# A change to a kernel

A Trainium2 kernel in raw Bass. Each change is traced through the code before it is run; then its result is given, and at the end why.

## The inputs

From the reference program:

~~~python
kernel_name = 'mk_cond_resid_d4_seqx_r4_8c1319'
~~~

The reference program's inputs, by name, type and shape:

~~~text
x: float32 [4, 512, 512]
fside_BxSx1_0: float32 [4, 512, 1]
cond_2048: float32 [4, 512]
L1_cond_W_emb: float32 [512, 1024]
L1_cond_b_emb: float32 [1024]
L1_cond_g_norm: float32 [512]
L1_cond_W_qkv: float32 [512, 1536]
L1_cond_g_q: float32 [32]
L1_cond_g_k: float32 [32]
L1_cond_W_out: float32 [512, 512]
L2_cond_W_ih: float32 [512, 1536]
L2_cond_W_hh: float32 [512, 1536]
L2_cond_b_ih: float32 [1536]
L2_cond_b_hh: float32 [1536]
L3_cond_ada_w: float32 [512, 3072]
L3_cond_ada_b: float32 [3072]
L3_cond_qkv_w: float32 [512, 6144]
L3_cond_qkv_b: float32 [6144]
L3_cond_out_w: float32 [2048, 512]
L3_cond_out_b: float32 [512]
L3_cond_ffn_w1: float32 [512, 2048]
L3_cond_ffn_b1: float32 [2048]
L3_cond_ffn_w2: float32 [2048, 512]
L3_cond_ffn_b2: float32 [512]
~~~

## The kernel

This version passes the check below. Parts that the changes do not touch are left out, as marked.

~~~python
from contextlib import ExitStack
import concourse.bass as bass
from concourse import mybir
F32 = mybir.dt.float32
F16 = mybir.dt.float16
I32 = mybir.dt.int32
I16 = mybir.dt.int16
U16 = mybir.dt.uint16
ALU = mybir.AluOpType
ACT = mybir.ActivationFunctionType
AX = mybir.AxisListType
P = 128
B, T, D = 4, 512, 512
TT = T // P
NT = B * TT
KD = D // P
TOPK = 5120
DIT_H, DIT_DH = 16, 128
INNER = DIT_H * DIT_DH
MLP = 4 * D
DIT_EPS = 1e-6
SCALE1, SHIFT1, SCALE2, SHIFT2 = range(4)
class Mem:
    def __init__(self, nc, ctx, phase=""):
        self.nc, self.ctx, self.phase = nc, ctx, phase
        self.sems = []
    def sb(self, name, shape, dt=F32):
        return self.ctx.enter_context(self.nc.sbuf_tensor(self.phase + name, shape, dt))
    def ps(self, name, shape, dt=F32):
        return self.ctx.enter_context(self.nc.psum_tensor(self.phase + name, shape, dt))
    def sem(self, name):
        if not self.sems:
            self.ctx.callback(self.clear)
        self.sems.append(self.nc.alloc_semaphore(name=self.phase + name))
        return self.sems[-1]
    def clear(self):
        self.nc.clear_and_free_semaphores(self.sems)
        self.nc.all_engine_barrier()
def at(i, n=1):
    return bass.ds(i, n)
class SplitBeside:
    SLOTS, WIDE = 2, 1536
    def __init__(self, m, jobs):
        self.pieces = []
        for src, hi, lo, scale in jobs:
# ... lines 46 to 49 left out
        self.stage = m.sb("split_stage", [P, self.SLOTS, self.WIDE])
        self.loaded = [m.sem(f"split_loaded_{s}") for s in range(self.SLOTS)]
        self.scaled, self.lo_done = m.sem("split_scaled"), m.sem("split_lo_done")
# ... lines 53 to 55 left out
        for j, (src, _, _, _) in enumerate(self.pieces):
# ... lines 57 to 59 left out
    def scalar(self, act):
        for j, (_, hi, _, scale) in enumerate(self.pieces):
            act.wait_ge(self.loaded[j % self.SLOTS], 16 * (j // self.SLOTS + 1))
            act.activation(hi, self.slot(j), ACT.Copy, scale=scale)
            act.activation(self.slot(j), self.slot(j), ACT.Copy, scale=scale).then_inc(self.scaled, 1)
    def pool(self, pool):
# ... lines 66 to 81 stand in the diff
        nmax = m.sb("nmax", [P, NT])
        rsum = m.sb("rsum", [P, NT])
# ... lines 84 to 96 left out
        before = m.sb("before", [P, NT])
        low = m.sb("low", [P, B])
        pair_of = [slice(0, 2), slice(2, 4)]
        part = [m.ps(f"part{g}", [P, 2]) for g in range(2)]
        total = [m.ps(f"total{g}", [P, 2]) for g in range(2)]
# ... lines 102 to 111 stand in the diff
        exp_done = m.sem("exp_done")
# ... lines 113 to 121 left out
        ties_counted = m.sem("ties_counted")
# ... lines 123 to 130 stand in the diff
            sp.dma_start(X[:], x_in.rearrange("b (t p) d -> p (b t) d", p=P)).then_inc(x_loaded, 16)
            sp.dma_start(fs[:], side).then_inc(side_loaded, 16)
            sp.dma_start(embt[:], cond.rearrange("(o b) d -> o b d", o=1).broadcast_to([P, B, D])).then_inc(side_loaded, 16)
# ... lines 134 to 142 stand in the diff
            act.wait_ge(max_ready, 1)
            with act.Fori(0, NT) as n:
                act.activation(adj[:, at(n), :], X[:, at(n), :], ACT.Exp, bias=nmax[:, at(n)],
# ... lines 146 to 160 stand in the diff
        BITS = 16
        @block.tensor
        def _(pe):
# ... lines 164 to 201 left out
            for f in range(2 * KD):
                for k in range(KD):
# ... lines 204 to 209 stand in the diff
            def step(ins):
                ins.then_inc(dv, 1)
                n_dv[0] += 1
                dve.wait_ge(dv, n_dv[0])
# ... lines 214 to 225 left out
            with dve.Fori(0, B) as b:
                for t in range(TT):
                    a = adj[:, at(b * TT + t), :].rearrange("p o d -> p (o d)")
                    dve.scalar_tensor_tensor(out=a, in0=a, scalar=rscale[:, at(b * TT + t)],
# ... lines 230 to 239 stand in the diff
                base, decided = half * (BITS + 1), half * BITS
# ... lines 241 to 285 left out
                if half == 0:
                    dve.memset(cand[:], 32768.0)
                    for b in range(B):
                        ins = dve.scalar_tensor_tensor(out=lo[:, b, :], in0=hi[:, b, :], scalar=found[:, 0, b:b + 1],
                                                       in1=lo[:, b, :], op0=ALU.is_equal, op1=ALU.mult)
# ... lines 291 to 297 stand in the diff
            dve.tensor_scalar(emb_scale[:, 0:KD], g_norm[:], XS, None, ALU.mult).then_inc(emb_params, 2)
            step(dve.tensor_copy(halves[:], found[:]))
            step(dve.tensor_scalar(halves[:, 0, :], halves[:, 0, :], 16, None, ALU.logical_shift_left))
            step(dve.tensor_tensor(tkey[:], halves[:, 0, :], halves[:, 1, :], ALU.bitwise_or))
# ... lines 302 to 308 stand in the diff
                    dve.tensor_scalar(eq[:, at(n), :], adj[:, at(n), :], thrf[:, at(b)], None,
                                      ALU.is_equal, ALU.add, accum_out=ties[:, at(n)]).then_inc(ties_counted, 1)
# ... lines 311 to 313 left out
            with dve.Fori(0, B) as b:
                for t in range(TT):
# ... lines 316 to 325 left out
                                             op0=ALU.is_le, op1=ALU.mult).then_inc(dv, 1)
# ... lines 327 to 332 stand in the diff
def flat(v):
    return v.rearrange("p o d -> p (o d)")
def products(pe, out, left, right, start, stop):
    (lh, ll), (rh, rl) = left, right
    pe.matmul(out, lh, rh, start=start, stop=False)
# ... lines 338 to 344 stand in the diff
        for a in range(src.shape[1]):
# ... lines 346 to 348 left out
    SLOTS = 3
    with ExitStack() as ctx:
        m = Mem(nc, ctx, name)
        stage = m.sb("w_stage", [P, SLOTS, WIDE])
        loaded = [m.sem(f"w_loaded_{s}") for s in range(SLOTS)]
        hi_done, lo_done = m.sem("w_hi_done"), m.sem("w_lo_done")
        block = ctx.enter_context(nc.Block())
        @block.sync
        def _(sp):
            for j, (src, _, _, w, _) in enumerate(pieces):
                if j >= SLOTS:
                    sp.wait_ge(lo_done, j - SLOTS + 1)
                sp.dma_start(stage[:, j % SLOTS, 0:w], src).then_inc(loaded[j % SLOTS], 16)
        @block.scalar
        def _(act):
            for j, (_, hi, _, w, scale) in enumerate(pieces):
                act.wait_ge(loaded[j % SLOTS], 16 * (j // SLOTS + 1))
                act.activation(hi, stage[:, j % SLOTS, 0:w], ACT.Copy, scale=scale).then_inc(hi_done, 1)
        @block.vector
        def _(dve):
            for j, (_, hi, lo, w, scale) in enumerate(pieces):
                dve.wait_ge(hi_done, j + 1)
                dve.scalar_tensor_tensor(out=lo, in0=stage[:, j % SLOTS, 0:w], scalar=scale, in1=hi, op0=ALU.mult,
                                         op1=ALU.subtract).then_inc(lo_done, 1)
class Heads:
    CREDIT = 2
    def __init__(self, m, S, PT, O, ident, scores, values, out, scale, lag=2):
        self.S, self.PT, self.O, self.ident = S, PT, O, ident
        self.scores, self.values, self.out, self.scale = scores, values, out, scale
        self.lag, self.slots = lag, 2 if lag == 2 else 4
        self.prob = m.sb("prob", [P, 2, D])
        self.turned = m.sb("turned", [P, self.slots, 2, TT, P], F16)
# ... lines 381 to 422 left out
        bias = self.nmax if self.scale == 1.0 else self.nbias
# ... lines 424 to 452 left out
    def run(self, eng, heads, first_unit, current, turn, done, beside=None, turn_lag=1, done_lag=None, tail=1,
            before=None):
# ... lines 455 to 476 left out
        for more in range(self.lag):
# ... lines 478 to 480 left out
class GroupedHeads(Heads):
    GROUP = 4
    def __init__(self, m, S, PT, O, ident, scores, values, out):
        super().__init__(m, S, PT, None, ident, scores, values, out, 1.0, lag=3)
# ... lines 485 to 499 left out
        bank, j = self.place(h, t)
# ... lines 501 to 511 left out
        half, j = self.place(h, t)
# ... lines 513 to 522 left out
        half, g = (h // self.GROUP) % 2, h // self.GROUP
# ... lines 524 to 532 left out
    def run(self, heads, first_unit, current, turn, done, beside, turn_lag=1, done_lag=3):
        end = heads * TT
        for i in range(end + done_lag):
# ... lines 536 to 539 left out
            if turn_lag <= i < end + turn_lag:
# ... lines 541 to 547 stand in the diff
    with ExitStack() as ctx:
# ... lines 549 to 551 left out
        gg = m.sb("gg", [P, 1, DH])
# ... lines 553 to 566 stand in the diff
        oh, ol = m.sb("attended_hi", [P, KD, T], F16), m.sb("attended_lo", [P, KD, T], F16)
        bank = [m.ps(f"bank{i}", [P, D]) for i in range(6)]
# ... lines 569 to 581 left out
        yl_ready = m.sem("yl_ready")
# ... lines 583 to 617 left out
        block = ctx.enter_context(nc.Block())
        @block.sync
        def _(sp):
            for j, g in enumerate(("L1_cond_g_q", "L1_cond_g_k")):
                sp.dma_start(g_qk[:, j, :], a[g].rearrange("(o d) -> o d", o=1).broadcast_to([P, DH]))\
                  .then_inc(cond_loaded, 16)
            store.sync(sp)
        @block.gpsimd
        def _(pool):
            hs.credits(pool)
            pool.sem_inc(xT_ready, 1)
            pool.wait_ge(rstd_ready, 1)
            def norm_rows(b):
                pool.wait_ge(xT_ready, b * KD + 1)
                for t in range(TT):
                    n = b * TT + t
                    pool.tensor_tensor(xn[:, t, :], X[:, n, :], rstd[:, n:n + 1].broadcast_to([P, D]), ALU.mult)\
                        .then_inc(xn_ready, 1)
            norm_rows(0)
            pool.wait_ge(rstd_ready, 2)
            for b in range(B):
                pool.wait_ge(lo4_done, (b + 1) * TT * 2)
                if b + 1 < B:
                    norm_rows(b + 1)
                store.pool(pool, b)
# ... lines 643 to 876 left out
HS = 64.0
# ... lines 878 to 890 stand in the diff
# ... lines 891 to 894 left out
        hi_done, lo_done = m.sem("gi_hi_done"), m.sem("gi_lo_done")
        block = ctx.enter_context(nc.Block())
        out_bank = bank[4:8]
        gi_rz, gi_n = gi
# ... lines 899 to 901 left out
        def _(sp):
            sp.dma_start(bias[:, 0:G], a["b_ih_columns"]).then_inc(bias_loaded, 16)
            sp.dma_start(bias[:, G:2 * G], a["b_hh_columns"]).then_inc(bias_loaded, 16)
        @block.gpsimd
        def _(pool):
            with pool.Fori(0, B) as b:
                for t in range(TT):
                    pool.wait_ge(x_turned, b * KD)
                    pool.tensor_copy(x32[:, t, :], flat(X[:, at(b * TT + t), :])).then_inc(x_copied, 1)
        @block.tensor
        def _(pe):
            with pe.Fori(0, B) as b:
                pe.wait_ge(x_copied, (b + 1) * TT)
                pe.wait_ge(xl_ready, b * KD)
                for k in range(KD):
                    for t in range(TT):
                        mm = pe.transpose(bank[k][:, t * P:(t + 1) * P], x32[:, t, k * P:(k + 1) * P],
                                          const["ident"][:])
                    mm.then_inc(x_turned, 1)
                pe.wait_ge(xl_ready, (b + 1) * KD)
                for g in range(G):
                    pe.wait_ge(out_taken, b * G + g + 1)
                    for k in range(KD):
                        mm = products(pe, out_bank[g % 4][:],
                                      (w_ih[0][:, k, g * P:(g + 1) * P], w_ih[1][:, k, g * P:(g + 1) * P]),
                                      (xh[:, k, :], xl[:, k, :]), k == 0, k == KD - 1)
                    mm.then_inc(sum_ready, 1)
# ... lines 929 to 966 left out
class WeightStore:
    WIDE = 512
    SLOTS = 2
    def __init__(self, nc, a):
        def scratch(name, shape):
            return nc.dram_tensor(name, shape, F16, kind="Internal").ap()
# ... lines 973 to 977 left out
        rows = lambda w: w.rearrange("(k p) n -> p k n", p=P)
        qkv = rows(a["L3_cond_qkv_w"])
        W = self.WIDE
        self.pieces = []
        wide = W // (KD * DIT_DH)
# ... lines 983 to 998 left out
        self.given = m.sb("given_w", [P, self.SLOTS, self.WIDE])
        self.parts = m.sb("parts_w", [P, self.SLOTS, 2 * self.WIDE], F16)
        self.loaded = [m.sem(f"piece_loaded_{s}") for s in range(self.SLOTS)]
        self.stored = [m.sem(f"piece_stored_{s}") for s in range(self.SLOTS)]
        self.scaled, self.hi_done, self.lo_done = m.sem("piece_scaled"), m.sem("piece_hi"), m.sem("piece_lo")
# ... lines 1004 to 1011 left out
        S = self.SLOTS
        for j in range(S):
            self.load(sp, j)
        for j, (_, dst, by_head) in enumerate(self.pieces):
# ... lines 1016 to 1025 left out
    def pool(self, pool, quarter):
        S = self.SLOTS
        n = len(self.pieces) // 4
        for j in range(quarter * n, (quarter + 1) * n):
# ... lines 1030 to 1044 left out
            for n, (hi, lo, src) in enumerate(pairs):
                pool.tensor_copy(hi, src).then_inc(self.hi_done, 1)
            self.parts_begun += len(pairs)
            pool.wait_ge(self.hi_done, self.parts_begun)
# ... lines 1049 to 1055 stand in the diff
    R_GATE, Z_GATE, N_GATE = range(3)
    first, second = range(HALF), range(HALF, KD)
    with ExitStack() as ctx:
        m = Mem(nc, ctx, "gru_")
        gi_rz, gi_n = gi
# ... lines 1061 to 1065 left out
        NOW = 2
# ... lines 1067 to 1078 left out
        turned = [ra_bank, rb_bank]
# ... lines 1080 to 1089 left out
        now_loaded = [m.sem(f"gi_now_loaded_{v}") for v in range(2)]
        now_taken = [m.sem(f"gi_now_taken_{v}") for v in range(2)]
# ... lines 1092 to 1097 stand in the diff
            sp.dma_start(b_hh[:], a["b_hh_columns"]).then_inc(start_loaded, 16)
            for v in range(2):
                sp.dma_start(gi_now[v][:], gi_rz[:, v * NOW:(v + 1) * NOW]).then_inc(now_loaded[v], 16)
            with sp.Fori(0, T // (2 * NOW) - 1) as n:
                for v in range(2):
# ... lines 1103 to 1113 stand in the diff
                return pe.matmul(bank[:, 0:HALF * 2 * B], scaled_ident[:],
# ... lines 1115 to 1138 left out
            with pe.Fori(0, T // (2 * NOW)) as n:
                for s in range(2 * NOW):
# ... lines 1141 to 1180 left out
                    low(nb, N_GATE, second, second, par)
# ... lines 1182 to 1190 stand in the diff
                        mm = pe.transpose(turned[w % 2][:, f * P:(f + 1) * P], hist[:, f, b, t * P:(t + 1) * P],
# ... lines 1192 to 1225 left out
        def _(dve):
# ... lines 1227 to 1255 left out
            with dve.Fori(0, T // 2) as pair:
                for par in range(2):
# ... lines 1258 to 1291 left out
                    dve.wait_ge(state_b, i + 2)
# ... lines 1293 to 1385 stand in the diff
        A = big[:, :, 0:D]
        xn = big[:, :, D:2 * D]
        y32 = big[:, :, 2 * D:3 * D]
        V = m.sb("V", [P, 2, TT, INNER], F16)
# ... lines 1390 to 1396 stand in the diff
        gates = m.sb("gates", [P, 2, D])
        rows = m.sb("bias_rows", [P, 2, D])
        gb = m.sb("gated_bias", [P, 2, D])
# ... lines 1400 to 1405 stand in the diff
        stats2 = m.sb("stats2", [P, TT, 6])
        mv2 = m.sb("mv2", [P, TT, 2])
        rstd2 = m.sb("rstd2", [P, TT])
        bank = [m.ps(f"bank{i}", [P, D]) for i in range(8)]
        work = bank[4:8]
# ... lines 1411 to 1416 stand in the diff
         hh_ready, hl_ready, mlp_sum, mlp_gated, out_ready, stored,
# ... lines 1418 to 1437 left out
        columns = lambda v, t: v[:, :, t * P:(t + 1) * P]
        x_rows = x_in.rearrange("b (t p) d -> p b t d", p=P)
        o_rows = out.rearrange("b (t p) d -> p b t d", p=P)
        flat_head = lambda v: v.rearrange("p o a e k n -> p (o a) e k n")
        block = ctx.enter_context(nc.Block())
        @block.sync
# ... lines 1444 to 1454 stand in the diff
                sp.wait_ge(stored, b * (16 * TT))
                sp.dma_start(gates[:], gates_dram[at(b), :, :].broadcast_to([P, 2, D])).then_inc(gates_loaded, 16)
# ... lines 1457 to 1464 stand in the diff
# ... lines 1465 to 1473 left out
# ... lines 1474 to 1479 stand in the diff
# ... lines 1480 to 1485 left out
        def _(pool):
            hs.credits(pool)
            pool.sem_inc(att_gated, 2)
            pool.sem_inc(mlp_gated, 2)
# ... lines 1490 to 1496 stand in the diff
                pool.tensor_tensor(gb_rest[:], gb[:, 1, :], gb[:, 0, :], ALU.subtract).then_inc(gated, 1)
                pool.wait_ge(x_loaded, (b + 1) * 16)
# ... lines 1499 to 1502 left out
                for t in range(TT):
                    pool.tensor_tensor(X[:, t, :], A[:, t, :], X[:, t, :], ALU.add).then_inc(x_again, 1)
                    pool.wait_ge(x_again, (b * TT + t) * 2 + 1)
# ... lines 1506 to 1512 stand in the diff
                    for t in range(TT):
# ... lines 1514 to 1520 stand in the diff
                    pe.wait_ge(mlp_gated, b * TT + 2)
                    pe.wait_ge(yl_ready, (b + 1) * KD)
# ... lines 1523 to 1627 left out
# ... lines 1628 to 1634 stand in the diff
                act.activation(rstd[:], mv[:, :, 1], ACT.Sqrt).then_inc(root_done, 1)
                for k in range(KD):
# ... lines 1637 to 1642 stand in the diff
# ... lines 1643 to 1694 left out
# ... lines 1695 to 1703 stand in the diff
                    dve.bn_stats(stats[:, t, :], given[:, t, :]).then_inc(stats_ready, 1)
# ... lines 1705 to 1716 left out
            def modulated_rows(n):
                for k in range(KD):
                    dve.wait_ge(rows_turned, n * KD + k + 1)
                    dve.tensor_scalar(y32[:, k, :], bank[k][:], mod[:, SCALE1, k, at(n)], mod[:, SHIFT1, k, at(n)],
                                      ALU.mult, ALU.add).then_inc(y_ready, 1)
# ... lines 1722 to 1729 stand in the diff
# ... lines 1730 to 1815 left out
def program(nc, a, out):
    rows = lambda w: w.rearrange("(k p) n -> p k n", p=P)
# ... lines 1818 to 1824 stand in the diff
        m = Mem(nc, ctx)
        const = {
            "ones16": m.sb("ones16", [P, P], F16),
            "ones32": m.sb("ones32", [P, P]),
            "below": m.sb("below", [P, P]),
            "ident": m.sb("ident", [P, P]),
            "ident16": m.sb("ident16", [P, P], F16),
        }
        made = m.sem("const_made")
        with nc.Block() as block:
            @block.gpsimd
            def _(pool):
                pool.memset(const["ones16"][:], 1.0).then_inc(made, 1)
                pool.memset(const["ones32"][:], 1.0).then_inc(made, 1)
                pool.wait_ge(made, 2)
                pool.affine_select(out=const["below"][:], in_=const["ones32"][:], compare_op=ALU.is_gt, fill=0.0,
                                   base=0, pattern=[[1, P]], channel_multiplier=-1)
                pool.affine_select(out=const["ident"][:], in_=const["ones32"][:], compare_op=ALU.is_equal, fill=0.0,
# ... lines 1843 to 1848 stand in the diff
            with ExitStack() as weights:
                w_qkv, w_out = parts(weights, "small_qkv", KD, 3 * D), parts(weights, "small_out", KD, D)
# ... lines 1851 to 1872 stand in the diff
    from concourse.bass_utils import run_bass_kernel_spmd
    nc = bacc.Bacc("TRN2", target_bir_lowering=False, num_devices=1)
    given = {k: np.asarray(v) for k, v in inputs.items()}
    given["side_columns"] = given["fside_BxSx1_0"].reshape(NT, P).T
    columns = lambda v: v.reshape(-1, P).T
    given["cond_columns"] = given["cond_2048"].reshape(B, KD, P).transpose(2, 1, 0)
    given["b_emb_columns"] = columns(given["L1_cond_b_emb"])
    given["b_ih_columns"] = columns(given["L2_cond_b_ih"])
# ... lines 1881 to 1886 stand in the diff
                              kind="ExternalInput").ap() for k in given}
# ... lines 1888 to 1891 left out
~~~

## The check

Each version is built for the chip and then run in the instruction-level simulator with its race detector on. The run must end, and the outputs must be finite and agree with the reference within bounds. A version can fail by a data race, a semaphore race, a deadlock, NaN or inf, wrong values, a read of memory that it has not written, or a refusal by the build. The simulator fills memory that was never written with NaN and refuses most reads of bytes that still belong to an earlier tile.

## Change 1, to the kernel above

~~~diff
--- before.py
+++ after.py
@@ -66,16 +66,16 @@
         for j, (_, hi, lo, _) in enumerate(self.pieces):
             pool.wait_ge(self.scaled, j + 1)
             pool.tensor_tensor(lo, self.slot(j), hi, ALU.subtract).then_inc(self.lo_done, 1)
-def topk_phase(nc, X, const, x_in, side, cond, jobs, a, mod):
+def topk_phase(nc, X, const, x_in, side, cond, jobs, a, mod, room, given, dit_mod, gates_dram):
     E = T * D // P
     with ExitStack() as ctx:
         m = Mem(nc, ctx, "edge_")
-        adj = m.sb("adj", [P, NT, D])
-        key = m.sb("key", [P, NT, D], I32)
+        adj = flat(room[:, 0]).bitcast(F32).rearrange("p (n d) -> p n d", n=NT)
+        key = flat(room[:, 1]).bitcast(I32).rearrange("p (n d) -> p n d", n=NT)
         hi = m.sb("key_hi", [P, B, E], I16)
         lo = m.sb("key_lo", [P, B, E], U16)
         mask = m.sb("mask", [P, B, E], F16)
-        embt = m.sb("embt", [P, B, D])
+        embt = given
         rank = m.sb("rank", [P, 2, D])
         zeros = m.sb("zeros", [P, D])
         fs = m.sb("fs", [P, NT])
@@ -102,10 +102,18 @@
         pref = m.ps("pref", [P, B, TT])
         c_T = m.sb("cond_T", [P, KD, B])
         w_emb = mask[:].bitcast(F32).rearrange("p b e -> p (b e)").rearrange("p (k n) -> p k n", k=KD)
-        emb_sum = m.ps("emb_sum", [P, 2 * KD, B])
         b_emb = m.sb("b_emb", [P, 2 * KD])
         g_norm = m.sb("g_norm", [P, KD])
         emb_scale, emb_shift = m.sb("emb_scale", [P, 2 * KD]), m.sb("emb_shift", [P, 2 * KD])
+        CHUNKS = (1, 0, 4, 3, 2, 5)
+        ada = [flat(t[:]).bitcast(F32).rearrange("p (c k n) -> p c k n", c=2, k=KD)[:, c] for t in (hi, lo)
+               for c in range(2)]
+        ada_b = m.sb("ada_b", [P, 6 * KD])
+        ada_shift = m.sb("ada_shift", [P, 4, KD])
+        row_sum = [m.ps(f"row_sum{i}", [P, D]) for i in range(2)]
+        emb_bank = m.ps("emb_sum", [P, 6 * KD, B])
+        emb_sum = emb_bank[:, 0:2 * KD]
+        col_sum = emb_bank[:, 2 * KD:6 * KD].rearrange("p (i f) b -> p i f b", i=4)
         x_loaded = m.sem("x_loaded")
         side_loaded = m.sem("side_loaded")
         max_ready = m.sem("max_ready")
@@ -123,8 +131,14 @@
         pref_ready = m.sem("pref_ready")
         search_over, emb_loaded, emb_ready = m.sem("search_over"), m.sem("emb_loaded"), m.sem("emb_ready")
         emb_params, mod_made = m.sem("emb_params"), m.sem("mod_made")
+        ada_loaded = [m.sem(f"ada_loaded_{i}") for i in range(4)]
+        ada_rows, row_ready, ada_cols, dit_mod_made = (m.sem(s) for s in ("ada_rows", "row_ready", "ada_cols",
+                                                                         "dit_mod_made"))
+        gate_b_loaded, gate_added, gates_stored = m.sem("gate_b_loaded"), m.sem("gate_added"), m.sem("gates_stored")
         dv = m.sem("topk_dve")
         split = SplitBeside(m, jobs)
+        row = split.stage[0:B].rearrange("p s n -> p (s n)").rearrange("p (i d) -> p i d", i=6)
+        gate_b = embt[0:B, 0:2, :]
         block = ctx.enter_context(nc.Block())
         @block.sync
         def _(sp):
@@ -134,9 +148,21 @@
             sp.dma_start(c_T[:], a["cond_columns"]).then_inc(emb_loaded, 16)
             sp.dma_start(b_emb[:], a["b_emb_columns"]).then_inc(emb_params, 16)
             sp.dma_start(g_norm[:], a["g_norm_columns"]).then_inc(emb_params, 16)
+            sp.dma_start(ada_b[:], a["ada_b_columns"]).then_inc(emb_params, 16)
             split.sync(sp)
             sp.wait_ge(search_over, 1)
             sp.dma_start(w_emb, a["L1_cond_W_emb"].rearrange("(k p) n -> p k n", p=P)).then_inc(emb_loaded, 16)
+            ada_w = a["L3_cond_ada_w"].rearrange("(k p) n -> p k n", p=P)
+            for i, j in enumerate(CHUNKS):
+                if i >= 4:
+                    sp.wait_ge(ada_rows, i - 3)
+                sp.dma_start(ada[i % 4], ada_w[:, :, j * D:(j + 1) * D]).then_inc(ada_loaded[i % 4], 16)
+            for e, j in enumerate(CHUNKS[4:]):
+                sp.dma_start(gate_b[:, e, :], a["L3_cond_ada_b"][j * D:(j + 1) * D].rearrange("(o d) -> o d", o=1)
+                             .broadcast_to([B, D])).then_inc(gate_b_loaded, 16)
+            sp.wait_ge(gate_added, 1)
+            sp.dma_start(gates_dram, row[:, 4:6, :]).then_inc(gates_stored, 16)
+            sp.wait_ge(gates_stored, 16)
         @block.scalar
         def _(act):
             act.preload_act_table(ACT.Exp)
@@ -146,15 +172,23 @@
                                accum_out=rsum[:, at(n)]).then_inc(exp_done, 1)
             split.scalar(act)
             act.wait_ge(emb_ready, 1)
-            act.wait_ge(emb_params, 34)
+            act.wait_ge(emb_params, 50)
             for f in range(2 * KD):
                 act.activation(mod[:, f, :], emb_sum[:, f, :], ACT.Identity, scale=emb_scale[:, f:f + 1],
                                bias=emb_shift[:, f:f + 1]).then_inc(mod_made, 1)
+            for i in range(6):
+                act.wait_ge(ada_rows, i + 1)
+                act.activation(row[:, i, :], row_sum[i % 2][0:B, :], ACT.Copy).then_inc(row_ready, 1)
+            act.wait_ge(ada_cols, 1)
+            for i in range(4):
+                for f in range(KD):
+                    act.activation(dit_mod[:, i, f, :], col_sum[:, i, f, :], ACT.Identity, scale=XS,
+                                   bias=ada_shift[:, i, f:f + 1]).then_inc(dit_mod_made, 1)
         @block.gpsimd
         def _(pool):
             pool.wait_ge(adj_done, NT)
             for t in range(TT):
-                v = adj[:].rearrange("p (b t) d -> p b t d", t=TT)[:, :, t, t * P:(t + 1) * P]
+                v = adj.rearrange("p (b t) d -> p b t d", t=TT)[:, :, t, t * P:(t + 1) * P]
                 pool.affine_select(out=v, in_=v, compare_op=ALU.not_equal, fill=-3.0e38, base=0,
                                    pattern=[[0, B], [-1, P]], channel_multiplier=1).then_inc(diag_done, 1)
             split.pool(pool)
@@ -204,6 +238,20 @@
                     mm = pe.matmul(emb_sum[:, f, :], w_emb[:, k, f * P:(f + 1) * P], c_T[:, k, :], start=(k == 0),
                                    stop=(k == KD - 1))
             mm.then_inc(emb_ready, 1)
+            for i in range(6):
+                pe.wait_ge(ada_loaded[i % 4], 16 * (i // 4 + 1))
+                if i >= 2:
+                    pe.wait_ge(row_ready, i - 1)
+                for k in range(KD):
+                    mm = pe.matmul(row_sum[i % 2][0:B, :], c_T[:, k, :], ada[i % 4][:, k, :], start=(k == 0),
+                                   stop=(k == KD - 1))
+                mm.then_inc(ada_rows, 1)
+            pe.wait_ge(mod_made, 2 * KD)
+            pe.wait_ge(row_ready, 4)
+            for i in range(4):
+                for f in range(KD):
+                    mm = pe.transpose(col_sum[:, i, f, :], row[:, i, f * P:(f + 1) * P], const["ident"][0:B, 0:B])
+            mm.then_inc(ada_cols, 1)
         @block.vector
         def _(dve):
             n_dv = [0]
@@ -230,10 +278,10 @@
                                              in1=embt[:, at(b), :].rearrange("p o d -> p (o d)"),
                                              op0=ALU.mult, op1=ALU.mult).then_inc(adj_done, 1)
             dve.wait_ge(diag_done, TT)
-            bits = adj[:].bitcast(I32)
-            step(dve.tensor_scalar(key[:], bits, 31, 0x7FFFFFFF, ALU.arith_shift_right, ALU.bitwise_and))
-            step(dve.tensor_tensor(key[:], key[:], bits, ALU.bitwise_xor))
-            k16 = key[:].rearrange("p n d -> p (n d)").bitcast(I16).rearrange("p (e two) -> p e two", two=2)
+            bits = adj.bitcast(I32)
+            step(dve.tensor_scalar(key, bits, 31, 0x7FFFFFFF, ALU.arith_shift_right, ALU.bitwise_and))
+            step(dve.tensor_tensor(key, key, bits, ALU.bitwise_xor))
+            k16 = key.rearrange("p n d -> p (n d)").bitcast(I16).rearrange("p (e two) -> p e two", two=2)
             dve.tensor_copy(hi[:].rearrange("p b e -> p (b e)"), k16[:, :, 1])
             step(dve.tensor_copy(lo[:].rearrange("p b e -> p (b e)"), k16[:, :, 0].bitcast(U16)))
             for half, src in enumerate((hi, lo)):
@@ -291,7 +339,10 @@
                     step(ins)
             dve.sem_inc(search_over, 1)
             dve.memset(emb_scale[:], XS)
-            dve.wait_ge(emb_params, 32)
+            dve.wait_ge(emb_params, 48)
+            for i in range(4):
+                dve.tensor_scalar(ada_shift[:, i], ada_b[:, CHUNKS[i] * KD:(CHUNKS[i] + 1) * KD],
+                                  1.0 if i in (SCALE1, SCALE2) else 0.0, XS, ALU.add, ALU.mult)
             step(dve.tensor_scalar(emb_shift[:], b_emb[:], XS, None, ALU.mult))
             step(dve.tensor_scalar(emb_shift[:, 0:KD], emb_shift[:, 0:KD], XS, None, ALU.add))
             step(dve.tensor_tensor(emb_shift[:, 0:KD], emb_shift[:, 0:KD], g_norm[:], ALU.mult))
@@ -302,7 +353,7 @@
             step(dve.tensor_scalar(tsign[:], tkey[:], 31, 0x7FFFFFFF, ALU.arith_shift_right, ALU.bitwise_and))
             step(dve.tensor_tensor(thr[:], tkey[:], tsign[:], ALU.bitwise_xor))
             thrf = thr[:].bitcast(F32)
-            eq = key[:].bitcast(F32)
+            eq = key.bitcast(F32)
             with dve.Fori(0, B) as b:
                 for t in range(TT):
                     n = b * TT + t
@@ -327,6 +378,9 @@
                     dve.wait_ge(dv, c + 2)
                     dve.tensor_tensor(xs, xs, r, ALU.add).then_inc(dv, 1)
             n_dv[0] += 3 * NT
+            dve.wait_ge(row_ready, 6)
+            dve.wait_ge(gate_b_loaded, 32)
+            dve.tensor_tensor(row[:, 4:6, :], row[:, 4:6, :], gate_b, ALU.add).then_inc(gate_added, 1)
 XS = 8.0
 WS = 32.0
 UNSCALE = 1.0 / (XS * WS)
@@ -338,7 +392,7 @@
     pe.matmul(out, lh, rl, start=False, stop=False)
     return pe.matmul(out, ll, rh, start=False, stop=stop)
 def split_weights(nc, name, jobs):
-    WIDE = 2048
+    WIDE = 3 * D
     pieces = []
     for src, hi, lo, scale in jobs:
         n = src.shape[2]
@@ -541,7 +595,7 @@
                 turn((i - turn_lag) // TT, (i - turn_lag) % TT, first_unit + (i - turn_lag))
             if done_lag <= i:
                 done((i - done_lag) // TT, (i - done_lag) % TT, first_unit + (i - done_lag))
-def small_attention_phase(nc, X, const, a, W, Wo, store, mod):
+def small_attention_phase(nc, X, const, a, W, Wo, store, mod, room):
     H, DH = 16, 32
     EPS = 1e-6
     w_qkv, w_out = W, Wo
@@ -553,14 +607,18 @@
         ss = m.sb("ss", [P, NT])
         rstd = m.sb("rstd", [P, NT])
         tmp = m.sb("tmp", [P, 2, D])
-        xn = m.sb("xn", [P, TT, D])
-        y32 = m.sb("y32", [P, KD, T])
+        half = [flat(room[:, i]) for i in range(2)]
+        wide = half[1].bitcast(F32)
+        raw = wide[:, 0:2 * TT * D].rearrange("p (t j d) -> p t j d", t=TT, j=2)
+        xn = wide[:, 2 * TT * D:3 * TT * D].rearrange("p (t d) -> p t d", t=TT)
+        y32 = wide[:, 3 * TT * D:4 * TT * D].rearrange("p (k t) -> p k t", k=KD)
         yh, yl = m.sb("yh", [P, KD, T], F16), m.sb("yl", [P, KD, T], F16)
-        raw = m.sb("raw", [P, TT, 2, D])
         vh, vl = m.sb("vh", [P, TT, D], F16), m.sb("vl", [P, TT, D], F16)
         ssq = m.sb("ssq", [P, TT, 2 * H])
         rq = m.sb("rq", [P, TT, 2 * H])
-        q4, k4 = m.sb("q4", [P, TT, H, 4, DH], F16), m.sb("k4", [P, TT, H, 4, DH], F16)
+        each = TT * H * 4 * DH
+        q4, k4 = (half[0][:, i * each:(i + 1) * each].rearrange("p (t h f d) -> p t h f d", t=TT, h=H, f=4)
+                  for i in range(2))
         qT, kT = m.sb("qT", [P, 2, T], F16), m.sb("kT", [P, 2, T], F16)
         O = m.sb("attended", [P, KD, T])
         O_rows = O[:].rearrange("p k (t c) -> p k t c", c=P)
@@ -878,13 +936,13 @@
 RS = 256.0
 GS = HS * RS
 GIS = 64.0
-def gate_input_phase(nc, X, const, a, w_ih, gi):
+def gate_input_phase(nc, X, const, a, given, w_ih, gi):
     G = 3 * KD
     with ExitStack() as ctx:
         m = Mem(nc, ctx, "gatein_")
         bias = m.sb("gate_bias", [P, 2 * G])
         col = m.sb("gate_col", [P, G])
-        x32 = m.sb("gi_x32", [P, TT, D])
+        x32 = given
         xh, xl = m.sb("gi_xh", [P, KD, T], F16), m.sb("gi_xl", [P, KD, T], F16)
         bank = [m.ps(f"gbank{i}", [P, D]) for i in range(8)]
         bias_loaded, col_ready = m.sem("bias_loaded"), m.sem("col_ready")
@@ -1049,7 +1107,7 @@
             for n, (hi, lo, src) in enumerate(pairs):
                 ins = pool.tensor_tensor(lo, src, hi, ALU.subtract)
             ins.then_inc(self.lo_done, 1)
-def gru_phase(nc, X, const, a, w_hh, gi, x_out):
+def gru_phase(nc, X, const, a, w_hh, gi, x_out, given, store, region, first_loaded):
     G = 3 * KD
     HALF = KD // 2
     A, Z = slice(0, HALF), slice(HALF, KD)
@@ -1092,6 +1150,7 @@
         back_turned, added, stored = m.sem("back_turned"), m.sem("added"), m.sem("gru_stored")
         block = ctx.enter_context(nc.Block())
         line = lambda v: v.rearrange("p f b s -> p (f b s)")
+        later = [1, 2, 3, 0]
         @block.sync
         def _(sp):
             sp.dma_start(h0[:], a["cond_columns"]).then_inc(start_loaded, 16)
@@ -1103,11 +1162,15 @@
                     sp.wait_ge(now_taken[v], n + 1)
                     sp.dma_start(gi_now[v][:], gi_rz[:, at(n * (2 * NOW) + (2 + v) * NOW, NOW)])\
                       .then_inc(now_loaded[v], 16)
+            for v in range(2):
+                sp.wait_ge(now_loaded[v], 16 * (T // (2 * NOW)))
+            sp.dma_start(region[1], store.out.rearrange("p e k n -> p e (k n)")).then_inc(first_loaded, 16)
+            sp.dma_start(region[0], store.v.rearrange("p e k n -> p e (k n)")).then_inc(first_loaded, 16)
             xo = x_out.rearrange("b (t p) d -> p (b t) d", p=P)
-            for b in range(B):
-                sp.wait_ge(added, (b + 1) * TT)
+            for i, b in enumerate(later[:-1]):
+                sp.wait_ge(added, (i + 1) * TT)
                 sp.dma_start(xo[:, b * TT:(b + 1) * TT, :], X[:, b * TT:(b + 1) * TT, :]).then_inc(stored, 16)
-            sp.wait_ge(stored, 16 * B)
+            sp.wait_ge(stored, 16 * (B - 1))
         @block.tensor
         def _(pe):
             def bring(bank, gate, fs, v, o):
@@ -1182,9 +1245,9 @@
                     high(nb, N_GATE, second, first, par)
                     low(nb, N_GATE, second, first, par).then_inc(nb_sum, 1)
             pe.wait_ge(kept, T)
-            for b in range(B):
-                for t in range(TT):
-                    w = b * TT + t
+            for i, b in enumerate(later):
+                for t in range(TT):
+                    w = i * TT + t
                     if w >= 2:
                         pe.wait_ge(added, w - 1)
                     for f in range(KD):
@@ -1293,93 +1356,20 @@
                     dve.wait_ge(hi_b, i + 2)
                     dve.tensor_tensor(new_parts[:, 1, Z, :, LAST], new[:, Z, :, LAST], new_parts[:, 0, Z, :, LAST],
                                       ALU.subtract).then_inc(lo_b, 1)
-            for w in range(NT):
-                dve.wait_ge(back_turned, w + 1)
-                dve.scalar_tensor_tensor(out=X[:, w, :], in0=turned[w % 2][:], scalar=1.0 / HS, in1=X[:, w, :],
-                                         op0=ALU.mult, op1=ALU.add).then_inc(added, 1)
-def dit_condition_phase(nc, const, a, store, mod, region, gates_dram, row_dram):
-    with ExitStack() as ctx:
-        m = Mem(nc, ctx, "ditcond_")
-        w = m.sb("ada_w", [P, 6, KD, D])
-        w_out = region[1][:].rearrange("p e (k n) -> p e k n", k=DIT_H)
-        w_v = region[0][:].rearrange("p e (k n) -> p e k n", k=KD)
-        c_T = m.sb("cond_T", [P, KD, B])
-        b_row = m.sb("ada_b_row", [B, 6, D])
-        row = m.sb("mod_row", [B, 6, D])
-        bv = m.sb("bv", [P, 3 * DIT_H])
-        bvh, bvl = m.sb("bv_hi", [P, DIT_H], F16), m.sb("bv_lo", [P, DIT_H], F16)
-        ob = m.sb("ob", [1, D])
-        col_sum = m.ps("col_sum", [P, 4, KD, B])
-        row_sum = [m.ps(f"row_sum{i}", [P, D]) for i in range(7)]
-        ada_loaded = [m.sem(f"ada_loaded_{i}") for i in range(6)]
-        side_loaded, out_loaded, v_loaded = m.sem("side_loaded"), m.sem("out_loaded"), m.sem("v_loaded")
-        cols_ready, rows_ready, bv_ready, mapped = (m.sem(s) for s in ("cols", "rows", "bv_ready", "mapped"))
-        bvh_ready, row_ready, ob_ready, stored = (m.sem(s) for s in ("bvh_ready", "row_ready", "ob_ready", "stored"))
-        block = ctx.enter_context(nc.Block())
-        chunks = (1, 0, 4, 3, 2, 5)
-        @block.sync
-        def _(sp):
-            sp.dma_start(c_T[:], a["cond_columns"]).then_inc(side_loaded, 16)
-            rows = a["L3_cond_ada_b"].rearrange("(o j d) -> o j d", o=1, d=D).broadcast_to([B, 6, D])
-            sp.dma_start(b_row[:], rows).then_inc(side_loaded, 16)
-            sp.dma_start(bv[:], a["qkv_b_columns"]).then_inc(side_loaded, 16)
-            sp.dma_start(ob[:], a["L3_cond_out_b"].rearrange("(o d) -> o d", o=1)).then_inc(side_loaded, 16)
-            for i, j in enumerate(chunks):
-                sp.dma_start(w[:, i], a["L3_cond_ada_w"].rearrange("(k p) n -> p k n", p=P)[:, :, j * D:(j + 1) * D])\
-                  .then_inc(ada_loaded[i], 16)
-            sp.dma_start(w_out, store.out).then_inc(out_loaded, 16)
-            sp.dma_start(w_v, store.v).then_inc(v_loaded, 16)
-            sp.wait_ge(row_ready, 6)
-            sp.dma_start(gates_dram, row[:, 4:6, :]).then_inc(stored, 16)
-            sp.wait_ge(ob_ready, 1)
-            sp.dma_start(row_dram, ob[:]).then_inc(stored, 16)
-            sp.wait_ge(stored, 32)
-            sp.wait_ge(v_loaded, 16)
-        @block.tensor
-        def _(pe):
-            pe.wait_ge(side_loaded, 64)
-            for i in range(6):
-                pe.wait_ge(ada_loaded[i], 16)
-                for k in range(KD):
-                    mm = pe.matmul(row_sum[i][0:B, :], c_T[:, k, :], w[:, i, k, :], start=(k == 0), stop=(k == KD - 1))
-                mm.then_inc(rows_ready, 1)
-            for i in range(4):
-                pe.wait_ge(row_ready, i + 1)
-                for f in range(KD):
-                    mm = pe.transpose(col_sum[:, i, f, :], row[:, i, f * P:(f + 1) * P], const["ident"][0:B, 0:B])
-            mm.then_inc(cols_ready, 1)
-            pe.wait_ge(bv_ready, 1)
-            pe.wait_ge(out_loaded, 16)
-            for h in range(DIT_H):
-                mm = products(pe, row_sum[6][0:1, :], (bvh[:, h:h + 1], bvl[:, h:h + 1]),
-                              (w_out[:, 0, h, :], w_out[:, 1, h, :]), h == 0, h == DIT_H - 1)
-            mm.then_inc(mapped, 1)
-        @block.vector
-        def _(dve):
-            dve.wait_ge(side_loaded, 64)
-            v = bv[:, 2 * DIT_H:3 * DIT_H]
-            dve.tensor_scalar(bvh[:], v, XS, None, ALU.mult).then_inc(bvh_ready, 1)
-            dve.wait_ge(bvh_ready, 1)
-            dve.scalar_tensor_tensor(out=bvl[:], in0=v, scalar=XS, in1=bvh[:], op0=ALU.mult, op1=ALU.subtract)\
-               .then_inc(bv_ready, 1)
-            for i, j in enumerate(chunks):
-                dve.wait_ge(rows_ready, i + 1)
-                dve.tensor_tensor(row[:, i, :], row_sum[i][0:B, :], b_row[:, j, :], ALU.add).then_inc(row_ready, 1)
-            dve.wait_ge(cols_ready, 1)
-            for i in range(4):
-                dve.tensor_scalar(mod[:, i], col_sum[:, i], 1.0 if i in (SCALE1, SCALE2) else 0.0, XS, ALU.add,
-                                  ALU.mult)
-            dve.wait_ge(mapped, 1)
-            dve.scalar_tensor_tensor(out=ob[:], in0=row_sum[6][0:1, :], scalar=UNSCALE, in1=ob[:], op0=ALU.mult,
-                                     op1=ALU.add).then_inc(ob_ready, 1)
-def dit_phase(nc, const, a, store, mod, region, gates_dram, row_dram, x_in, out):
+            for i, b in enumerate(later):
+                for t in range(TT):
+                    w, n = i * TT + t, b * TT + t
+                    dve.wait_ge(back_turned, w + 1)
+                    dve.scalar_tensor_tensor(out=given[:, t, :] if b == 0 else X[:, n, :], in0=turned[w % 2][:],
+                                             scalar=1.0 / HS, in1=X[:, n, :], op0=ALU.mult,
+                                             op1=ALU.add).then_inc(added, 1)
+def dit_phase(nc, const, a, store, mod, region, given, first_loaded, gates_dram, x_in, out):
     H, DH = DIT_H, DIT_DH
     FT = MLP // P
     C = INNER // D
     with ExitStack() as ctx:
         m = Mem(nc, ctx, "dit_")
         X = m.sb("X", [P, TT, D])
-        given = m.sb("given_x", [P, TT, D])
         yh, yl = m.sb("yh", [P, KD, T], F16), m.sb("yl", [P, KD, T], F16)
         big = m.sb("big", [P, TT, INNER])
         O = big
@@ -1390,7 +1380,7 @@
         hid = V[:].rearrange("p e t n -> p e (t n)").rearrange("p e (f t) -> p e f t", f=FT)
         qk = m.sb("qk", [P, 2, 2, 2, T], F16)
         oT = [[V[:, e, slot, :].rearrange("p (h q) -> p h q", h=H) for e in range(2)] for slot in range(2)]
-        cut = lambda r, k: r[:].rearrange("p e (k n) -> p e k n", k=k)
+        cut = lambda r, k: r.rearrange("p e (k n) -> p e k n", k=k)
         w_v, w_1 = cut(region[0], KD), cut(region[0], KD)
         w_out, w_2 = cut(region[1], H), cut(region[1], FT)
         w_qk = m.sb("w_qk", [P, 2, 2, 2, KD, DH], F16)
@@ -1400,6 +1390,7 @@
         gb_rest = m.sb("gated_bias_rest", [P, D])
         qk_b = m.sb("qk_b", [P, 3 * H])
         b_1 = m.sb("b_1", [P, FT])
+        bvh, bvl = m.sb("bv_hi", [P, H], F16), m.sb("bv_lo", [P, H], F16)
         stats = m.sb("stats", [P, TT, 6])
         mv = m.sb("mv", [P, TT, 2])
         rstd = m.sb("rstd", [P, TT])
@@ -1411,6 +1402,7 @@
         tile_bank = [bank[6], bank[7], bank[0], bank[1]]
         wv_loaded, w1_loaded, wo_loaded, w2_loaded = (m.sem(s) for s in "wv_loaded w1_loaded wo_loaded w2_loaded".split())
         wqk_loaded = [m.sem(f"wqk_loaded_{i}") for i in range(2)]
+        bvh_ready, bv_ready, mapped, rows_ready = (m.sem(s) for s in "bvh_ready bv_ready mapped rows_ready".split())
         (stats_taken, params_loaded, x_loaded, gates_loaded, b_scaled, gated, a_begun, stats_ready, mv_ready, var_ready,
          root_done, rstd_ready, xn_ready, rows_turned, y_ready, yh_ready, yl_ready, v_sum, vh_ready, vl_ready,
          qk_sum, qk_hi, qk_lo, o_turned, oh_ready, ol_ready, att_sum, att_gated, a_ready, x_again, hid_sum, hid_ready,
@@ -1444,11 +1436,13 @@
         def _(sp):
             sp.dma_start(qk_b[:], a["qkv_b_columns"]).then_inc(params_loaded, 16)
             sp.dma_start(b_1[:], a["ffn_b1_columns"]).then_inc(params_loaded, 16)
-            sp.dma_start(rows[:, 0, :], row_dram.broadcast_to([P, D])).then_inc(params_loaded, 16)
+            sp.dma_start(rows[:, 0, :], a["L3_cond_out_b"].rearrange("(o d) -> o d", o=1).broadcast_to([P, D])).then_inc(params_loaded, 16)
             sp.dma_start(rows[:, 1, :], a["L3_cond_ffn_b2"].rearrange("(o d) -> o d", o=1).broadcast_to([P, D]))\
               .then_inc(params_loaded, 16)
+            sp.sem_inc(x_loaded, 16)
+            sp.wait_ge(first_loaded, 32)
             sp.sem_inc(wv_loaded, 16)
-            sp.dma_start(given[:], x_rows[:, 0, :, :]).then_inc(x_loaded, 16)
+            sp.sem_inc(wo_loaded, 16)
             def batch(b, more):
                 def load_qk(h, parity):
                     sp.dma_start(w_qk[:, parity], flat_head(store.qk[:, at(h)])).then_inc(wqk_loaded[parity], 16)
@@ -1457,8 +1451,6 @@
                 sp.wait_ge(qk_sum, b * (2 * H))
                 load_qk(0, 0)
                 load_qk(1, 1)
-                sp.wait_ge(mlp_sum, b * TT)
-                sp.dma_start(w_out, store.out).then_inc(wo_loaded, 16)
                 sp.wait_ge(v_sum, (b + 1) * (TT * C))
                 sp.dma_start(w_1, store.w1).then_inc(w1_loaded, 16)
                 if more:
@@ -1474,6 +1466,9 @@
                 sp.dma_start(w_2, store.w2).then_inc(w2_loaded, 16)
                 sp.wait_ge(hid_sum, (b + 1) * FT)
                 sp.dma_start(w_v, store.v).then_inc(wv_loaded, 16)
+                if more:
+                    sp.wait_ge(mlp_sum, (b + 1) * TT)
+                    sp.dma_start(w_out, store.out).then_inc(wo_loaded, 16)
                 for t in range(TT):
                     sp.wait_ge(out_ready, b * TT + t + 1)
                     sp.dma_start(o_rows[:, at(b), t, :], X[:, t, :]).then_inc(stored, 16)
@@ -1490,7 +1485,9 @@
             pool.sem_inc(hl_ready, 2)
             pool.sem_inc(vl_ready, C)
             pool.wait_ge(params_loaded, 64)
+            pool.wait_ge(rows_ready, 1)
             with pool.Fori(0, B) as b:
+                pool.wait_ge(yl_ready, (b + 1) * KD)
                 pool.wait_ge(gates_loaded, (b + 1) * 16)
                 pool.tensor_tensor(gb[:], gates[:], rows[:], ALU.mult).then_inc(gated, 1)
                 pool.wait_ge(gated, b * 2 + 1)
@@ -1506,7 +1503,6 @@
                     pool.tensor_tensor(X[:, t, :], X[:, t, :], gb_rest[:], ALU.add).then_inc(x_again, 1)
         @block.tensor
         def _(pe):
-            pe.wait_ge(b_scaled, 1)
             def turn_rows(n):
                 pe.wait_ge(xn_ready, n * TT + TT)
                 for k in range(KD):
@@ -1514,7 +1510,18 @@
                         mm = pe.transpose(bank[k][:, t * P:(t + 1) * P], xn[:, t, k * P:(k + 1) * P],
                                           const["ident"][:])
                     mm.then_inc(rows_turned, 1)
+            def map_bias(heads):
+                for h in heads:
+                    left = lambda v: v[:, h:h + 1].broadcast_to([P, P])
+                    mm = products(pe, bank[7][:], (left(bvh), left(bvl)), (w_out[:, 0, h, :], w_out[:, 1, h, :]),
+                                  h == 0, h == H - 1)
+                return mm
+            pe.wait_ge(bv_ready, 1)
+            pe.wait_ge(wo_loaded, 16)
+            map_bias(range(H // 2))
             turn_rows(0)
+            map_bias(range(H // 2, H)).then_inc(mapped, 1)
+            pe.wait_ge(rows_ready, 1)
             def batch(b, more):
                 with pe.Fori(0, TT) as t:
                     pe.wait_ge(wv_loaded, (b + 1) * 16)
@@ -1628,7 +1635,6 @@
             batch(B - 1, False)
         @block.scalar
         def _(act):
-            act.wait_ge(b_scaled, 1)
             act.sem_inc(hid_ready, 4)
             def parts_of_rows(n):
                 act.wait_ge(var_ready, n + 1)
@@ -1637,6 +1643,7 @@
                     act.wait_ge(y_ready, n * KD + k + 1)
                     act.activation(yh[:, k, :], y32[:, k, :], ACT.Copy).then_inc(yh_ready, 1)
             parts_of_rows(0)
+            act.wait_ge(b_scaled, 1)
             def batch(b, more):
                 with act.Fori(0, TT) as t:
                     for c in range(C):
@@ -1695,9 +1702,6 @@
             batch(B - 1, False)
         @block.vector
         def _(dve):
-            dve.wait_ge(params_loaded, 64)
-            dve.tensor_scalar(qk_b[:], qk_b[:], XS * WS, None, ALU.mult).then_inc(b_scaled, 1)
-            dve.wait_ge(b_scaled, 1)
             def normed_rows(n):
                 dve.wait_ge(x_loaded, (n + 1) * 16)
                 for t in range(TT):
@@ -1722,8 +1726,18 @@
                 for k in range(KD):
                     dve.wait_ge(yh_ready, n * KD + k + 1)
                     dve.tensor_tensor(yl[:, k, :], y32[:, k, :], yh[:, k, :], ALU.subtract).then_inc(yl_ready, 1)
+            dve.wait_ge(params_loaded, 64)
+            dve.tensor_scalar(bvh[:], qk_b[:, 2 * H:3 * H], XS, None, ALU.mult).then_inc(bvh_ready, 1)
+            dve.wait_ge(bvh_ready, 1)
+            dve.scalar_tensor_tensor(out=bvl[:], in0=qk_b[:, 2 * H:3 * H], scalar=XS, in1=bvh[:], op0=ALU.mult,
+                                     op1=ALU.subtract).then_inc(bv_ready, 1)
             normed_rows(0)
             modulated_rows(0)
+            dve.tensor_scalar(qk_b[:, 0:2 * H], qk_b[:, 0:2 * H], XS * WS, None, ALU.mult).then_inc(b_scaled, 1)
+            dve.wait_ge(b_scaled, 1)
+            dve.wait_ge(mapped, 1)
+            dve.scalar_tensor_tensor(out=rows[:, 0, :], in0=bank[7][:], scalar=UNSCALE, in1=rows[:, 0, :],
+                                     op0=ALU.mult, op1=ALU.add).then_inc(rows_ready, 1)
             def batch(b, more):
                 with dve.Fori(0, TT) as t:
                     for c in range(C):
@@ -1818,7 +1832,6 @@
     x_gru = nc.dram_tensor("x_gru", (B, T, D), F32, kind="Internal").ap()
     store = WeightStore(nc, a)
     gates_dram = nc.dram_tensor("gates", (B, 2, D), F32, kind="Internal").ap()
-    row_dram = nc.dram_tensor("out_bias_row", (1, D), F32, kind="Internal").ap()
     def parts(ctx, name, k, n):
         return [Mem(nc, ctx).sb(f"{name}_{e}", [P, k, n], F16) for e in ("hi", "lo")]
     with ExitStack() as ctx:
@@ -1843,6 +1856,11 @@
                                    base=0, pattern=[[1, P]], channel_multiplier=-1)
                 pool.affine_select(out=const["ident16"][:], in_=const["ones16"][:], compare_op=ALU.is_equal,
                                    fill=0.0, base=0, pattern=[[1, P]], channel_multiplier=-1)
+        room = m.sb("room", [P, 2, 2, KD * INNER], F16)
+        region = [room[:, 0], room[:, 1]]
+        given = m.sb("given_x", [P, TT, D])
+        dit_mod = m.sb("dit_mod", [P, 4, KD, B])
+        first_loaded = m.sem("first_weights_loaded")
         with ExitStack() as inner:
             X = Mem(nc, inner).sb("X", [P, NT, D])
             mod = Mem(nc, inner).sb("small_mod", [P, 2 * KD, B])
@@ -1851,22 +1869,20 @@
                 topk_phase(nc, X, const, a["x"], a["side_columns"], a["cond_2048"],
                            [(rows(a["L1_cond_W_qkv"]), w_qkv[0][:], w_qkv[1][:], WS),
                             (rows(a["L1_cond_W_out"]), w_out[0][:], w_out[1][:], WS)],
-                           a, mod)
-                small_attention_phase(nc, X, const, a, w_qkv, w_out, store, mod)
+                           a, mod, room, given, dit_mod, gates_dram)
+                small_attention_phase(nc, X, const, a, w_qkv, w_out, store, mod, room)
             with ExitStack() as weights:
                 gates_in = Mem(nc, weights)
-                gi = (gates_in.sb("gi_rz", [P, T, 2, KD, 2, B], F16), gates_in.sb("gi_n", [P, T + 1, KD, B]))
+                gi = (room[:].rearrange("p i e n -> p (i e n)")
+                      .rearrange("p (t g k e b) -> p t g k e b", t=T, g=2, k=KD, e=2), gates_in.sb("gi_n", [P, T + 1, KD, B]))
                 w_hh = parts(weights, "w_hh", KD, 3 * D)
                 with ExitStack() as deeper:
                     w_ih = parts(deeper, "w_ih", KD, 3 * D)
                     split_weights(nc, "gru_", [(rows(a["L2_cond_W_ih"]), w_ih[0][:], w_ih[1][:], WS),
                                                (rows(a["L2_cond_W_hh"]), w_hh[0][:], w_hh[1][:], RS)])
-                    gate_input_phase(nc, X, const, a, w_ih, gi)
-                gru_phase(nc, X, const, a, w_hh, gi, x_gru)
-        mod = m.sb("dit_mod", [P, 4, KD, B])
-        region = [m.sb(f"weights{i}", [P, 2, KD * INNER], F16) for i in range(2)]
-        dit_condition_phase(nc, const, a, store, mod, region, gates_dram, row_dram)
-        dit_phase(nc, const, a, store, mod, region, gates_dram, row_dram, x_gru, out)
+                    gate_input_phase(nc, X, const, a, given, w_ih, gi)
+                gru_phase(nc, X, const, a, w_hh, gi, x_gru, given, store, region, first_loaded)
+        dit_phase(nc, const, a, store, dit_mod, region, given, first_loaded, gates_dram, x_gru, out)
 def kernel(**inputs):
     import numpy as np
     import concourse.bacc as bacc
@@ -1881,6 +1897,7 @@
     given["b_hh_columns"] = columns(given["L2_cond_b_hh"])
     given["qkv_b_columns"] = columns(given["L3_cond_qkv_b"])
     given["ffn_b1_columns"] = columns(given["L3_cond_ffn_b1"])
+    given["ada_b_columns"] = columns(given["L3_cond_ada_b"])
     given["g_norm_columns"] = columns(given["L1_cond_g_norm"])
     arrays = {f"in_{k}": np.ascontiguousarray(v) for k, v in given.items()}
     args = {k: nc.dram_tensor(f"in_{k}", arrays[f"in_{k}"].shape, mybir.dt.from_np(arrays[f"in_{k}"].dtype),
~~~

### Trace

1. The hunks in order.
 - Top-k buffers: `adj`, `key` become views of `room`; `embt = given`; `ada` views `hi`/`lo`; `row` views `split.stage`; two `row_sum` banks; `emb_sum` and `col_sum` share `emb_bank`.
 - Top-k engines: SP loads six ada chunks and two gate biases; ACT copies rows and makes `dit_mod`; PE runs six row sums and 16 transposes; DVE makes `ada_shift` and adds the gate bias; `emb_params` thresholds become 48/50.
 - `split_weights`: `WIDE` 2048 to 1536. Small attention: `raw`, `xn`, `y32`, `q4`, `k4` move into `room`.
 - Gate input: `x32 = given`. GRU: batch order `later`, batch 0 into `given`, weight loads into `region`.
 - `dit_condition_phase` is removed; its bias mapping goes to the DiT phase (`bvh`, `bvl`, `bank[7]`, `mapped`, `rows_ready`); `w_out` loads move.
 - Program: `room`, `given`, `dit_mod`, `first_loaded` are allocated early.

2. View sizes. `room` is 2*2*8192 F16, 64 KiB per partition. One half is 32768 B = 8192 F32 = 16*512, which fits `adj` and `key`. `hi` holds 4*2048 I16 = 16384 B = 4096 F32 = 2*4*512, so two ada chunks each in `hi` and `lo`. In small attention `raw` takes 4096 F32, `xn` and `y32` 2048 each, exactly 8192; `q4` and `k4` take 8192 F16 each, exactly one half. `gi_rz` is 512*2*4*2*4 = 32768 F16, all of `room`. These close.

3. Space at the tightest visible point, `split_weights`: 65536 (`room`) + 8192 (`given`) + 32768 (`X`) + 32832 (`gi_n`) + 24576 + 24576 (`w_hh`, `w_ih`) + 18432 (stage) + 2048 (constants) + 384 (`dit_mod`, `mod`) = 209344 B. The Trainium skill's SBUF page gives about 208 KiB usable, 212992 B, so it fits. Top-k exchanges equal sizes and grows by about 416 B; its full sum depends on lines left out.

4. PSUM in top-k: the printed tensors are `part` 2, `total` 2, `pref`, `row_sum` 2, `emb_bank`, eight in all. `emb_bank` is 24*4*4 = 384 B, inside a bank. Could the transposes collide with ACT reading `emb_sum` there? `pe.wait_ge(mod_made, 2 * KD)` puts them after all eight reads. `row_sum` for i=2 waits `row_ready` 1, for i=5 waits 4: the previous user of that bank has been read.

5. Ada loads. Chunks 0..3 go into `hi`/`lo` after `sp.wait_ge(search_over, 1)`; DVE issues that increment after the search, whose counts it must consume, and `w_emb` over `mask` rests on the same point. Chunk 4 waits `ada_rows` 1 and chunk 5 waits 2, matching slots 0 and 1; PE waits 16*(i//4+1), 16 then 32. `gate_b` overwrites `embt` after its `adj` use, which precedes the search. These close.

6. `emb_params`: three DMAs give 48, DVE then adds 2, and ACT waits 50. DVE's increment comes after its own wait for 48, so no other mix reaches 50. `ada_shift` is written earlier on DVE than that increment, with stepped instructions in between. It closes.

7. `row` is partitions 0..3 of `split.stage`, [2, 1536] seen as six rows of 512. Slot 0 is rows 0..2 and slot 1 is rows 3..5. Who last uses the stage under its old name? `pool.tensor_tensor(lo, self.slot(j), hi, ALU.subtract).then_inc(self.lo_done, 1)` on Pool reads it. The new writer is `act.activation(row[:, i, :], row_sum[i % 2][0:B, :], ACT.Copy)`. Is ACT's write after Pool's last reads?

8. ACT's waits after `split.scalar(act)` and before the write: `emb_ready`, `emb_params` 50, `ada_rows` i+1. `ada_rows` comes from PE, which waits `ada_loaded`; that comes from SP after `search_over` and `split.sync(sp)`. `search_over` comes from DVE. DVE's printed wait on Pool is `dve.wait_ge(diag_done, TT)`, which Pool signals before `split.pool(pool)`. `split.pool(pool)` is Pool's last call in that block, so nothing later on Pool signals anyone.

9. Can SP supply the edge? The body of `split.sync`'s loop is left out (lines 57 to 59). Three lines are the size of the condition, wait and load that `split_weights` prints: `sp.wait_ge(lo_done, j - SLOTS + 1)`. With two slots, that form waits before the load of piece j for the subtraction of piece j-2. With n pieces, the last load waits `lo_done` n-1-2+1 = n-2. The subtractions of pieces n-2 and n-1, one in each slot, are then awaited by nobody.

10. ACT's own order does not help: ACT waits `loaded` and increments `scaled`, and Pool runs behind it. On time Pool would usually finish during the long search, but no semaphore says so. The Trainium skill's overview states that engines run in parallel and synchronize only through semaphores. So Pool's read of slot 0, partitions 0..3, and ACT's write of row 0 are unordered; likewise slot 1 and row 3. Before the change the stage was touched again only after the phase's closing barrier.

11. The remaining `row` users: transposes wait `row_ready` 4, DVE's add waits `row_ready` 6 and `gate_b_loaded` 32, and the store waits `gate_added`. These close.

12. GRU. `now_loaded[v]` totals 16*(1 + 127) = 2048 = `16 * (T // (2 * NOW))`, so the gate DMAs out of `room` have landed before `region` is overwritten. `first_loaded` outlives the phase and DiT waits 32. Batches 1, 2, 3 are stored (`stored` 48) and batch 0 stays in `given`, marked by `sp.sem_inc(x_loaded, 16)`.

13. DiT. `map_bias` accumulates in `bank[7]` while `turn_rows(0)` uses banks 0..3; the first product starts at h=0 and the last stops at h=15. DVE reads after `mapped`; PE and Pool wait `rows_ready`. ACT needs `b_scaled` only after `parts_of_rows(0)`, which DVE's `modulated_rows(0)` needs first, so no cycle. The `w_out` reload waits `mlp_sum` (b+1)*TT, after the last use of `w_2` in the same region.

14. An open edge is Pool's last stage reads against ACT's row copies, in the first phase. Values would likely be right by timing, but a race detector follows semaphores, so a data race is the forecast. The doubt is a wait on `lo_done` in lines left out.

Verdict before the run: it fails with a data race (chance of passing: 27 in 100).

### Result

The version failed with a data race.

~~~text
RaceCondition: Single-core race (core 0)
WRITE(edge_split_stage) without proper synchronization with prior op READ(edge_split_stage) which is Pool instruction #22, but this WRITE is only synchronized with Pool instructions through #21.
Prior Instruction I-226 :  PL TensorTensor wait:S[edge_split_scaled]>=7 out=[dt.float16@small_out_lo_set+1024:[[2048, 128], [1, 512]]] in=[dt.float32@edge_split_stage_set:[[3072, 128], [1, 512]], dt.float16@small_out_hi_set+1024:[[2048, 128], [1, 512]]] op=AluOpType.subtract  update:S[edge_split_lo_done]++1
Current Instruction I-170 : ACT Activation wait:S[edge_ada_rows]>=1 out=[dt.float32@edge_split_stage_set:[[3072, 4], [1, 512]]] in=[dt.float32@edge_row_sum0_set:[[512, 4], [1, 512]], 0, 1, 0] func=ActivationFunctionType.Copy  update:S[edge_row_ready]++1
~~~

## Trying a fix

Steps 7 to 10 found it: Pool #22, gated by `edge_split_scaled` at 7, is piece 6's read of slot 0; ACT I-170, gated by `edge_ada_rows` at 1, writes row 0 there. Coverage stops at #21. ACT must await every `lo_done` before its first row copy, covering slot 1 too.

~~~diff
--- before.py
+++ after.py
@@ -177,4 +177,5 @@
                 act.activation(mod[:, f, :], emb_sum[:, f, :], ACT.Identity, scale=emb_scale[:, f:f + 1],
                                bias=emb_shift[:, f:f + 1]).then_inc(mod_made, 1)
+            act.wait_ge(split.lo_done, len(split.pieces))
             for i in range(6):
                 act.wait_ge(ada_rows, i + 1)
~~~

Pool increments `lo_done` once per piece, so the count `len(split.pieces)` is reached only after its last stage read; all six row copies then follow both slots' reads. No cycle arises: Pool needs only `adj_done` and `scaled`, and ACT has issued all of `scaled` in `split.scalar(act)`. No space is added. The remaining risk is a second fault hidden in the large change, especially in GRU or DiT lines left out. Chance of passing: 80 in 100.

The patched version passed the check.

The passing run confirms that the copies into `row` are now ordered after Pool's stage reads; the patched version was not run on a chip. The wait cures the fault and keeps the whole change. It is stricter than needed: row 0 also waits for the last piece of slot 1, which it does not overwrite. So the try's "ACT must await every `lo_done` before its first row copy" is too strong: the wait for that piece could stand before row 3. A wait on `lo_done` on SP before the first ada load would also order the copies, through `ada_loaded` and `ada_rows`.

## Why change 1 failed

The deciding rule, from the message, is that a write must be synchronized with a prior read of the same bytes on another engine. The Trainium skill's overview states that engines run in parallel and synchronize only through semaphores. Before the change, no printed line of this block wrote the stage after Pool's last subtractions, and the phase's closing barrier stood before any later use.

On a chip the order is equally unenforced, and a late Pool would subtract from overwritten data. The long search makes that unlikely in time; not run.

The trace in hindsight. The forecast was right, and steps 7 to 10 decided it. Step 3 is false, though apart from the failure: it calls `split_weights` the tightest visible point, but the printed tensors live in top-k already sum to 209888 B, more than its 209344 B and still under 212992 B. Step 9 guessed the body of `split.sync` from the form in `split_weights`; the message confirms that the last read of slot 0 is not covered. For slot 1, row 3, it says nothing; the patched version's wait covers it too. That both versions built and ran settles the doubt on the top-k space sum in step 3. The message settles that no wait on `lo_done` in left-out lines covers the read it names.

To carry over. When a scratch buffer gets a second use with no barrier in between, check that each new write is ordered, by a wait or a chain of waits, after the last accesses of the old use to the same bytes on every other engine, and often also, by a wait or an explicit drain, after those on the writing engine itself; a slot-reuse wait in the loader does not by itself cover the final pieces.
